# A change to a kernel

A Trainium2 kernel in raw Bass. Each change is traced through the code before it is run; then its result is given, and at the end why.

## The kernel

This version passes the check below. Parts that the changes do not touch are left out, as marked.

~~~python
from contextlib import ExitStack
import numpy as np
import concourse.bass as bass
from concourse import mybir
F32 = mybir.dt.float32
BF16 = mybir.dt.bfloat16
I32 = mybir.dt.int32
F32R = mybir.dt.float32r
ALU = mybir.AluOpType
ACT = mybir.ActivationFunctionType
AX = mybir.AxisListType
P = 128
NB = 16
GB = 4
NG = NB // GB
TG = GB * P
# ... lines 17 to 21 left out
HEADS, DK = 16, 8
HEAD_TILES = 4
VW = 32
HALF = P // 2
# ... lines 26 to 28 left out
MOE = {
# ... lines 30 to 33 left out
for _m in MOE.values():
    _m["NR"] = _m["E"] * _m["F"] // P
    _m["NC"] = _m["NR"] + _m["SH"] // P
    _m["EG"] = 4
SCALE_ROUTED = 2.5
LAG = 4
GATES, UPS, WEIGHTED, HIDDEN, BROADCAST = 2, 4, 3, 5, 6
# ... lines 41 to 54 left out
CONST = dict(ident=(P, P), causal=(P, P), up=(P, 2 * P), rowmask=(P, HEAD_TILES), low=(P, 2), sign=(P, 2))
def columns(table):
    at, n = {}, 0
    for name, (rows, cols) in table.items():
        at[name] = (rows, n, cols)
        n += cols
    return at, n
SMALL_AT, SMALL_N = columns(SMALL)
CONST_AT, CONST_N = columns(CONST)
class Place:
    def __init__(self):
        self.no, self.n0, self.r0, self.d0, self.k0 = {}, {}, {}, {}, {}
        n = r = d = k = 0
        for at, (p, m) in enumerate(MOE.items()):
            self.no[p], self.n0[p], self.r0[p], self.d0[p], self.k0[p] = NG * at, n, r, d, k
            n += NG * m["NC"]
            r += NG * m["NR"]
            d += NG * (m["NC"] - 1)
            k += NG * m["NR"] // m["PER"]
for _m in MOE.values():
    _m["PER"] = 2 if _m["F"] > P else 1
    _m["SHARED"] = _m["NC"] - _m["NR"]
    _m["CHUNKS"] = [_m["NR"] + i for i in range(_m["SHARED"])] + list(range(_m["NR"]))
PLACE = Place()
class Steps:
    def __init__(self, eng, sem):
        self.eng, self.sem, self.n = eng, sem, 0
# ... lines 82 to 87 left out
    def restart(self):
        if self.n:
            self.settle()
        self.eng.sem_clear(self.sem)
        self.n = 0
def build(nc, small_d, const_d, constb_d, x_d, ctx_d, mask_d, moe_d, out_d, wrow_d, phases=PHASES):
    last = NG * phases
    with ExitStack() as ctx:
        def sb(name, shape, dt=F32):
            return ctx.enter_context(nc.sbuf_tensor(name, shape, dt))
# ... lines 98 to 102 left out
        def sem(name):
            if name not in sems:
                sems[name] = ctx.enter_context(nc.semaphore(name))
            return sems[name]
        T = ctx.enter_context(nc.psum_tensor("T", [P, TG], F32))
        Y = ctx.enter_context(nc.psum_tensor("Y", [P, TG], F32))
        B = [ctx.enter_context(nc.psum_tensor(f"B{i}", [P, TG], F32)) for i in range(6)]
# ... lines 110 to 115 left out
        WCOLS = max(m["NC"] for m in MOE.values()) * P
        w_hi = [sb(f"{n}_hi", [P, WCOLS], F32R) for n in ("gate", "up", "down")]
        w_raw, w_lo = zip(*[two_views(f"{n}_lo", [P, WCOLS]) for n in ("gate", "up", "down")])
        def S(name, a=0, b=None):
            rows, at, cols = SMALL_AT[name]
            return small[0:rows, at + a:at + (cols if b is None else b)]
        def K(name):
            rows, at, cols = CONST_AT[name]
            return const[0:rows, at:at + cols]
# ... lines 125 to 138 left out
        shared, shared_r = two_views("shared", [P, 29 * TG])
        class Area:
            def __init__(self):
                self.at = 0
            def tile(self, shape, of=shared):
                n = int(np.prod(shape[1:]))
                a = of[0:shape[0], self.at:self.at + n]
                self.at += n
                assert self.at <= 29 * TG
                if len(shape) == 3:
                    a = a.rearrange("p (a b) -> p a b", a=shape[1])
                elif len(shape) == 4:
                    a = a.rearrange("p (a b c) -> p a b c", a=shape[1], b=shape[2])
                return a
# ... lines 153 to 164 left out
            nc.vector.tensor_scalar(var[:], mv[:, :, 1], LN_EPS, None, ALU.add).then_inc(sem("var_ready"), 1)
        def norm_apply(dve, g, s, h):
            dve.wait_ge(sem("rstd_ready"), s + 2)
            for j in range(GB):
                ins = nc.vector.tensor_scalar(xhat[h][:, j * P:(j + 1) * P], token_tile(g, j),
                                              mv[:, j, 0:1], rstd[:, j:j + 1], ALU.subtract, ALU.mult)
            ins.then_inc(sem("xhat_ready"), 1)
        def finish_dve(dve, g, s):
            dve.wait_ge(sem("yt_ready"), s)
            nc.vector.tensor_tensor(X[:, bass.ds(g * TG, TG)], X[:, bass.ds(g * TG, TG)], T[:],
                                    ALU.add).then_inc(sem("x_updated"), 1)
            dve.wait_ge(sem("x_updated"), s)
        def finish_pe(pe, s):
            pe.wait_ge(sem("xhat_t_ready"), s + 1)
            pe.wait_ge(sem("ysb_ready"), s)
            for j in range(GB):
                ins = nc.tensor.transpose(T[:, j * P:(j + 1) * P], ysb[:, j * P:(j + 1) * P], ident)
            ins.then_inc(sem("yt_ready"), 1)
        def norm_pe(pe, s, h):
            pe.wait_ge(sem("xhat_ready"), s + 1)
            if not isinstance(s, int) or s > 1:
                pe.wait_ge(sem("x_updated"), s - 1)
            elif s == 1:
                pe.wait_ge(sem("xhat_t_ready"), s)
            for j in range(GB):
                ins = nc.tensor.transpose(T[:, j * P:(j + 1) * P], xhat[h][:, j * P:(j + 1) * P], ident)
            ins.then_inc(sem("xt_ready"), 1)
        def norm_act(act, s, h):
            act.wait_ge(sem("xt_ready"), s + 1)
            nc.scalar.copy(xhat_t[h][:], T[:]).then_inc(sem("xhat_t_ready"), 1)
        def result_act(act, p, s):
            act.wait_ge(sem("y_ready"), s + 1)
            if not isinstance(s, int) or s > 0:
                act.wait_ge(sem("yt_ready"), s)
            nc.scalar.activation(ysb[:], Y[:], ACT.Identity, bias=ybias[:, p:p + 1],
                                 scale=tgate[:, p:p + 1]).then_inc(sem("ysb_ready"), 1)
        def weights_hi(act, p, g, which=(0, 1, 2)):
# ... lines 202 to 220 stand in the diff
            ins.then_inc(sem(f"w_lo{p}"), 1)
        def stages(eng, p, st=None):
            if st:
                st.restart()
            for g in range(NG):
                yield g, (g + NG - 1) % NG, (g + 1) % NG, g % 2
                if st:
                    st.restart()
        def pairs(eng, p, st=None):
            if st:
                st.restart()
            for r in range(NG // 2):
                yield 2 * r, 2 * r + 1, (2 * r + 2) % NG
                if st:
                    st.restart()
        area0 = Area()
        sm = [area0.tile([P, TG]) for i in range(2)]
        def p0_pe(pe):
            for g in range(NG):
                h = g % 2
                pe.wait_ge(sem(f"ctx_loaded{g}"), 16)
                if g >= 2:
                    pe.wait_ge(sem("p0_masked"), g - 1)
                for j in range(GB):
                    kt = CT[:, g * TG + j * P:g * TG + (j + 1) * P]
                    ins = nc.tensor.matmul(B[h][:, j * P:(j + 1) * P], kt, kt, start=True, stop=True)
                ins.then_inc(sem("p0_scores"), 1)
                if g > 0:
                    finish_pe(pe, g)
                pe.wait_ge(sem("p0_masked"), g + 1)
                pe.wait_ge(sem("xhat_ready"), g + 1)
                if g > 0:
                    pe.wait_ge(sem("ysb_ready"), g)
                for j in range(GB):
                    o, q = Y[:, j * P:(j + 1) * P], xhat[h][:, j * P:(j + 1) * P]
                    nc.tensor.matmul(o, q, sm[h][:, j * P:(j + 1) * P], start=True, stop=False)
                    ins = nc.tensor.matmul(o, q, ident, start=False, stop=True)
                ins.then_inc(sem("y_ready"), 1)
                norm_pe(pe, g + 1, 1 - h)
        def p0_dve(dve, st):
            for g in range(NG):
                h = g % 2
                st.restart()
# ... lines 264 to 266 left out
                nc.vector.tensor_tensor(
                    sm[h][:].rearrange("p (j t) -> p j t", j=GB),
                    B[h][:].rearrange("p (j t) -> p j t", j=GB),
                    K("causal").unsqueeze(1).to_broadcast([P, GB, P]), ALU.mult).then_inc(sem("p0_masked"), 1)
# ... lines 271 to 275 left out
        def p0_act(act):
            for g in range(NG):
                result_act(act, 0, g)
# ... lines 279 to 319 left out
        def setup_dve(dve, st):
            st.restart()
# ... lines 322 to 324 left out
            v.tensor_scalar(slots[:], S("slot_init"), S("slot_scale"), None, ALU.mult).then_inc(sem("setup_slots"), 1)
            dve.wait_ge(sem("setup_mm"), 1)
            for k, w in enumerate((wqh, wkc, wvc, wvo)):
                st.add(v.tensor_copy(w[:], B[2][:, k * P:(k + 1) * P]))
            for k, b in enumerate(("qb", "kb", "vb", "bo4", "bo5", "bo6")):
                st.add(v.tensor_tensor(bcols[:, k:k + 1], B[3][:, k:k + 1], S(b), ALU.add))
            st.add(v.tensor_tensor(brz[:], S("bih", 0, 2), S("bhh", 0, 2), ALU.add))
            st.add(v.tensor_scalar(rtau[:], S("tau"), -1.0, None, ALU.mult))
            st.add(v.tensor_scalar(minus_r[:], ident, -1.0, None, ALU.mult))
            st.settle()
            st.add(v.tensor_tensor(rtau[:], rtau[:], S("tau"), ALU.max))
            st.settle()
            st.add(v.tensor_scalar(rtau[:], rtau[:], 0.1, None, ALU.add))
            st.settle()
            st.add(v.reciprocal(rtau[:], rtau[:]))
            dve.wait_ge(sem("setup_mm"), 2)
            st.add(v.tensor_copy(hs_t[:], B[4][:, 0:SLOTS]))
            st.add(v.tensor_copy(mean_t[:], B[4][:, SLOTS:SLOTS + 1]))
            st.settle()
            v.engine_nop().then_inc(sem("setup_slots"), 2)
            dve.wait_ge(sem("setup_mm"), 3)
            st.add(v.tensor_tensor(b1x[:], B[5][0:SLOT_HID, 0:1], S("b1"), ALU.add))
            for c in range(2):
                st.add(v.tensor_scalar(gh_rz[:, c, :], B[5][:, SLOTS * (c + 1):SLOTS * (c + 2)],
                                       brz[:, c:c + 1], None, ALU.add))
            st.add(v.tensor_scalar(gh_n[:], B[5][:, 3 * SLOTS:4 * SLOTS], S("bhh", 2, 3), None, ALU.add))
            st.add(v.tensor_tensor(bcols[:, 6:7], B[4][:, P:P + 1], S("ob"), ALU.add))
            st.settle()
            for p, k in ((2, 6), (4, 3), (5, 4), (6, 5)):
                st.add(v.tensor_tensor(ybias[:, p:p + 1], bcols[:, k:k + 1], tgate[:, p:p + 1], ALU.mult))
            for p in (4, 6):
                for k in range(2):
                    st.add(v.tensor_scalar(b_low[p][:, k, :], S(f"b{'qk'[k]}{p}"), K("low")[:, k:k + 1], None, ALU.mult))
            st.add(v.tensor_scalar(mtmp[:], mask_i[:], 0, None, ALU.is_equal))
            st.settle()
            st.add(v.tensor_scalar(maskb[:], mtmp[:].unsqueeze(1).to_broadcast([P, GB, P]), MASKED, None, ALU.mult))
            st.settle()
            v.engine_nop().then_inc(sem("setup_done"), 1)
        area1 = Area()
# ... lines 364 to 371 stand in the diff
        route = {}
        for p, m in MOE.items():
            E, NGR = m["E"], m["E"] // m["EG"]
            t = dict(
                vals=sb(f"vals{p}", [P, GB, E + 8 - m["K"]]), rep=sb(f"rep{p}", [P, GB, 8]),
                work=sb(f"work{p}", [P, GB, E + 8 - m["K"]]), m8=sb(f"m8_{p}", [P, GB, 8]),
                msk=sb(f"msk{p}", [P, GB, E]), sig=sb(f"sig{p}", [P, GB, E]),
                w=sb(f"w{p}", [P, GB, E]), tot=sb(f"tot{p}", [P, GB]), rec=sb(f"rec{p}", [P, GB]),
                comb=sb(f"comb{p}", [P, GB, E]), r1=sb(f"r1_{p}", [P, GB, E]))
            if m["GK"]:
                t.update(
                    s=sb(f"s{p}", [P, GB * NGR, 4]), pair=sb(f"pair{p}", [P, GB * NGR, 6]),
                    gv=sb(f"gv{p}", [P, GB, NGR + 8 - m["GK"]]), grep=sb(f"grep{p}", [P, GB, 8]),
                    gwork=sb(f"gwork{p}", [P, GB, NGR + 8 - m["GK"]]), gm=sb(f"gm{p}", [P, GB, NGR]),
                    gz=sb(f"gz{p}", [P, GB, NGR]), ms=sb(f"ms{p}", [P, GB * NGR, 4]))
            route[p] = t
        def route_setup(st):
            for p, m in MOE.items():
                t = route[p]
                st.add(nc.vector.memset(t["vals"][:], LOWEST))
                st.add(nc.vector.memset(t["rep"][:], LOWEST))
                if m["GK"]:
                    st.add(nc.vector.memset(t["gv"][:], LOWEST))
                    st.add(nc.vector.memset(t["grep"][:], LOWEST))
            st.settle()
        def top_k(st, vals, m8, rep, work, k):
            for j in range(GB):
                st.add(nc.vector.max(out=m8[:, j, :], in_=vals[:, j, :]))
            st.settle()
            if k < 8:
                st.add(nc.vector.tensor_copy(rep[:, :, 0:k], m8[:, :, 0:k]))
                st.settle()
            else:
                rep = m8
            yield
            for j in range(GB):
                st.add(nc.vector.match_replace(out=work[:, j, :], in_to_replace=rep[:, j, :],
                                               in_values=vals[:, j, :], imm_value=TAKEN))
# ... lines 410 to 412 left out
        def normed(dve, st, t, E, factor, eps):
# ... lines 414 to 421 left out
            v.scalar_tensor_tensor(t["comb"][:], t["w"][:], factor, per_expert(t["rec"][:], E),
                                   ALU.mult, ALU.mult).then_inc(sem("comb_ready"), 1)
        def logits_of(p):
            return T[:, 0:GB * MOE[p]["E"]].rearrange("p (j e) -> p j e", j=GB)
        def route_top2(dve, st, p, g):
            m, t, v = MOE[p], route[p], nc.vector
            E, k = m["E"], PLACE.no[p] + g
# ... lines 429 to 433 left out
            v.tensor_tensor(t["r1"][:], t["vals"][:, :, 0:E], t["m8"][:, :, 0:1].to_broadcast([P, GB, E]),
                            ALU.subtract).then_inc(sem("shifted"), 1)
# ... lines 436 to 439 left out
            st.add(v.tensor_tensor(t["w"][:], t["sig"][:], t["msk"][:], ALU.mult))
            st.settle()
            yield from normed(dve, st, t, E, 1.0, 0.0)
        def route_groups(dve, st, p, g):
            m, t, v = MOE[p], route[p], nc.vector
            E, NGR = m["E"], m["E"] // m["EG"]
            dve.wait_ge(sem("logits_read"), PLACE.no[p] + g + 1)
# ... lines 447 to 449 left out
            at = 0
            for d in (1, 2, 3):
                st.add(v.tensor_tensor(t["pair"][:, :, at:at + 4 - d], t["s"][:, :, 0:4 - d],
                                       t["s"][:, :, d:4], ALU.add))
                at += 4 - d
# ... lines 455 to 465 left out
            st.add(v.tensor_tensor(t["ms"][:], t["s"][:], gm, ALU.mult))
            if fill:
                st.add(v.tensor_scalar(t["gz"][:], t["gm"][:], 1.0, -fill, ALU.subtract, ALU.mult))
# ... lines 469 to 480 left out
            st.add(v.tensor_tensor(t["w"][:], t["sig"][:], t["msk"][:], ALU.mult))
# ... lines 482 to 485 left out
        class When:
            def __init__(self, p):
                NC = MOE[p]["NC"]
                early = dict(xt=0, logits=3, result=6, turn=NC - 4)
                first = dict(xt=4, logits=6, result=8, turn=NC - 1)
                final = dict(xt=9, result=6)
                self.at = {}
                for g, table in enumerate((first, early, early, final)):
                    for what, i in table.items():
                        self.at[what, g * NC + i] = g
                    if g < NG - 1:
                        self.at["stats", g * NC + NC - 4] = g
                self.at["turn0", 2] = 0
            def group(self, what, n):
                return self.at.get((what, n))
        WHEN = {p: When(p) for p in MOE}
        def product(out, w, cols, hi, lo, start=True, stop=True):
            nc.tensor.matmul(out, w_hi[w][:, cols], lo, start=start, stop=False)
            nc.tensor.matmul(out, w_hi[w][:, cols], hi, start=False, stop=False)
            return nc.tensor.matmul(out, w_lo[w][:, cols], hi, start=False, stop=stop)
        def after_down(eng, p, n):
            g, i = divmod(n, MOE[p]["NC"])
            if i == MOE[p]["NC"] - 1:
                eng.wait_ge(sem("y_ready"), NG * p + g + 1)
            else:
                eng.wait_ge(sem("down_mm"), PLACE.d0[p] + n - g + 1)
        def moe_pe(pe, p):
            m, when, n0, k0 = MOE[p], WHEN[p], PLACE.n0[p], PLACE.no[p]
            NC, E = m["NC"], m["E"]
            pe.wait_ge(sem(f"w_lo{p}"), NG)
            def logits(g):
                pe.wait_ge(sem("xhat_t_ready"), NG * p + g + 1)
                for j in range(GB):
                    ins = nc.tensor.matmul(logits_of(p)[:, j, :], xhat_t[g % 2][:, j * P:(j + 1) * P], S(f"Wr{p}"),
                                           start=True, stop=True)
                ins.then_inc(sem("logits"), 1)
            def turn(g):
                pe.wait_ge(sem("comb_ready"), k0 + g + 1)
                for j in range(GB):
                    ins = nc.tensor.transpose(T[0:E, j * P:(j + 1) * P], route[p]["comb"][:, j, :], ident)
                ins.then_inc(sem("turned"), 1)
            def normed(g):
                pe.wait_ge(sem("xhat_ready"), NG * p + g + 1)
                for j in range(GB):
                    ins = nc.tensor.transpose(T[:, j * P:(j + 1) * P], xhat[g % 2][:, j * P:(j + 1) * P], ident)
                ins.then_inc(sem("xt_ready"), 1)
            def result(g):
                s = NG * p + g
                pe.wait_ge(sem("ysb_ready"), s)
                for j in range(GB):
                    ins = nc.tensor.transpose(T[:, j * P:(j + 1) * P], ysb[:, j * P:(j + 1) * P], ident)
                ins.then_inc(sem("yt_ready"), 1)
            logits(0)
            for n in range(NG * NC + LAG):
                if n < NG * NC:
                    g, i = divmod(n, NC)
                    if i == 0:
                        pe.wait_ge(sem("x_lo_ready"), k0 + g + 1)
                    at = m["CHUNKS"][i] * P
                    if n >= GATES:
                        pe.wait_ge(sem("sg_ready"), n0 + n - GATES + 1)
# ... lines 547 to 553 stand in the diff
                if g is not None:
                    turn(0)
                g = when.group("xt", n)
                if g is not None and NG * p + g + 1 < last:
                    if g == NG - 1:
                        pe.wait_ge(sem("x_updated"), NG * p + g)
                    else:
                        pe.wait_ge(sem("w_row_ready"), k0 + g + 1)
                    normed(g + 1)
                g = when.group("logits", n)
                if g is not None:
                    pe.wait_ge(sem("x_lo_ready"), k0 + g + 2)
                    logits(g + 1)
                g = when.group("result", n)
                if g is not None:
                    if g == NG - 1:
                        pe.wait_ge(sem("w_row_ready"), k0 + g + 1)
                    else:
                        pe.wait_ge(sem("logits_read"), k0 + g + 2)
                    result(g)
                g = when.group("turn", n)
                if g is not None:
                    pe.wait_ge(sem("x_updated"), NG * p + g)
                    turn(g + 1)
                c = n - LAG
                if c >= 0:
# ... lines 580 to 589 stand in the diff
            NC, E = m["NC"], m["E"]
            def scores(g):
                if m["GK"]:
                    act.wait_ge(sem("logits"), k0 + g + 1)
                    nc.scalar.activation(route[p]["sig"][:], logits_of(p), ACT.Sigmoid)\
                        .then_inc(sem("logits_read"), 1)
                else:
                    act.wait_ge(sem("shifted"), k0 + g + 1)
                    nc.scalar.activation(route[p]["sig"][:], route[p]["r1"][:], ACT.Exp)\
                        .then_inc(sem("exp_ready"), 1)
            def turned(g):
                act.wait_ge(sem("turned"), k0 + g + 1)
                if k0 + g:
                    act.wait_ge(sem("w_stored"), 16 * (k0 + g))
                nc.scalar.copy(w_row[0:E, :], T[0:E, :]).then_inc(sem("w_row_ready"), 1)
            act.wait_ge(sem("y_ready"), NG * p)
# ... lines 606 to 618 stand in the diff
                if g is not None and NG * p + g + 1 < last:
                    s = NG * p + g + 1
                    norm_act(act, s, s % 2)
                    if g < NG - 1:
                        nc.scalar.copy(x_hi[(g + 1) % 2], T[:]).then_inc(sem("x_hi_ready"), 1)
                g = when.group("logits", n - (1 if m["GK"] else 4))
                if g is not None:
                    scores(g + 1)
# ... lines 627 to 638 stand in the diff
            for k in range(PLACE.k0[p], PLACE.k0[p] + NG * m["NR"] // m["PER"]):
                LOADED[k] = LOADED.get(k - BROADCAST, 0) + 16 * max(1, P // m["F"])
        def tile_loaded(p, k):
            k += PLACE.k0[p]
            return sem(f"bcs_loaded{k % BROADCAST}"), LOADED[k]
        def moe_sp(sp, p):
            m, k0 = MOE[p], PLACE.no[p]
            NR, E, PER = m["NR"], m["E"], m["PER"]
            for g in range(NG):
                sp.wait_ge(sem("w_row_ready"), k0 + g + 1)
                sp.dma_start(wrow_d[k0 + g, 0:E, :], w_row[0:E, :]).then_inc(sem("w_stored"), 16)
                sp.wait_ge(sem("w_stored"), 16 * (k0 + g + 1))
                for r in range(NR // PER):
                    k = g * NR // PER + r
                    loaded, _ = tile_loaded(p, k)
                    if k >= BROADCAST:
                        sp.wait_ge(sem("sgw_ready"), PLACE.r0[p] + PER * (k - BROADCAST + 1))
                    to = bcs[(PLACE.k0[p] + k) % BROADCAST]
                    if m["F"] < P:
                        for half in range(2):
                            sp.dma_start(to[half * HALF:(half + 1) * HALF, :],
                                         wrow_d[k0 + g, 2 * r + half, :].partition_broadcast(HALF)).then_inc(loaded, 16)
                    else:
                        sp.dma_start(to, wrow_d[k0 + g, r, :].partition_broadcast(P)).then_inc(loaded, 16)
        def moe_pool(pool, p):
            m, when, n0 = MOE[p], WHEN[p], PLACE.n0[p]
            NC, NR, SHARED = m["NC"], m["NR"], m["SHARED"]
            gp = nc.gpsimd
            def power(s):
                pool.wait_ge(sem("var_ready"), s + 1)
                gp.tensor_tensor(rstd[:], var[:], minus_half[:], ALU.pow).then_inc(sem("rstd_ready"), 1)
            def apply(s, js):
                pool.wait_ge(sem("rstd_ready"), s + 2)
                for j in js:
                    ins = gp.tensor_scalar(xhat[s % 2][:, j * P:(j + 1) * P], token_tile(s % NG, j),
                                           mv[:, j, 0:1], rstd[:, j:j + 1], ALU.subtract, ALU.mult)
                if GB - 1 in js:
                    ins.then_inc(sem("xhat_ready"), 1)
            power(NG * p + 1)
            apply(NG * p + 1, range(GB))
            for n in range(NG * NC):
                g, i = divmod(n, NC)
                if i >= SHARED:
                    r = g * NR + i - SHARED
                    loaded, count = tile_loaded(p, r // m["PER"])
                    pool.wait_ge(loaded, count)
                    pool.wait_ge(sem("sg_ready"), n0 + n + 1)
                    if n >= WEIGHTED:
                        pool.wait_ge(sem("hh_ready"), n0 + n - WEIGHTED + 1)
                    gp.tensor_tensor(sgw[n % WEIGHTED], sg[n % WEIGHTED],
                                     bcs[(PLACE.k0[p] + r // m["PER"]) % BROADCAST], ALU.mult)\
                        .then_inc(sem("sgw_ready"), 1)
                s = NG * p + g + 2
                if g < NG - 1 and s < last:
                    if when.group("stats", n - 1) is not None:
                        power(s)
                    if when.group("stats", n - 2) is not None:
                        apply(s, (0, 1))
                    if when.group("stats", n - 3) is not None:
                        apply(s, (2, 3))
        def moe_dve(dve, st, p):
            m, when, n0, k0 = MOE[p], WHEN[p], PLACE.n0[p], PLACE.no[p]
            NC, NR, SHARED = m["NC"], m["NR"], m["SHARED"]
            st.restart()
            norm_stats(st, 1)
            dve.wait_ge(sem("x_hi_ready"), k0 + 1)
            nc.vector.tensor_tensor(x_lo[0], xhat_t[0][:], x_hi[0].bitcast(F32), ALU.subtract)\
                .then_inc(sem("x_lo_ready"), 1)
# ... lines 707 to 732 stand in the diff
                    nc.vector.tensor_tensor(x_lo[(g + 1) % 2], T[:], x_hi[(g + 1) % 2].bitcast(F32), ALU.subtract)\
                        .then_inc(sem("x_lo_ready"), 1)
                g = when.group("logits", n - 1)
                if g is not None:
                    pieces = routing(dve, st, p, g + 1)
                next(pieces, None)
                g = when.group("result", n)
                if g is not None:
                    finish_dve(dve, (g + NG - 1) % NG, NG * p + g)
                g = when.group("stats", n)
                if g is not None and NG * p + g + 2 < last:
                    norm_stats(st, (g + 2) % NG)
        area2 = Area()
        k2, q2, v2, pr2, pn2, pt2, aq2 = ([area2.tile([P, TG]) for i in range(2)] for _ in range(7))
        mx2, nb2, rs2, ri2 = ([sb(f"{n}{i}", [P, GB]) for i in range(2)] for n in ("mx2_", "nb2_", "rs2_", "ri2_"))
        SCALE2 = float(P) ** -0.5
        def tiles(j):
            return slice(j * P, (j + 1) * P)
        def p2_pe(pe):
            p, mm = 2, nc.tensor.matmul
            def kv(g, h):
                pe.wait_ge(sem("cg_ready"), g + 1)
                mm(B[3 * h][:], wkc[:], cg[h][:], start=True, stop=True).then_inc(sem("k_mm2"), 1)
                for j in range(GB):
                    ins = mm(B[3 * h + 1][:, tiles(j)], cg[h][:, tiles(j)], wvc[:], start=True, stop=True)
                ins.then_inc(sem("v_mm2"), 1)
            def q(g, h):
                pe.wait_ge(sem("xhat_t_ready"), NG * p + g + 1)
                mm(B[3 * h + 2][:], wqh[:], xhat_t[h][:], start=True, stop=True).then_inc(sem("q_mm2"), 1)
            def score(g, h):
                pe.wait_ge(sem("qk_ready2"), 2 * g + 2)
                for j in range(GB):
                    ins = mm(B[3 * h][:, tiles(j)], q2[h][:, tiles(j)], k2[h][:, tiles(j)], start=True, stop=True)
                ins.then_inc(sem("score_mm2"), 1)
            def turn(g, h):
                pe.wait_ge(sem("pn_ready2"), g + 1)
                pe.wait_ge(sem("v_ready2"), g + 1)
# ... lines 770 to 777 left out
            def result(g, h):
                pe.wait_ge(sem("aq_ready2"), g + 1)
                pe.wait_ge(sem("ysb_ready"), NG * p + g)
                mm(Y[:], S("oWT"), aq2[h][:], start=True, stop=True).then_inc(sem("y_ready"), 1)
# ... lines 782 to 799 left out
        def p2_act(act):
# ... lines 801 to 815 left out
            def turned(g, h):
                act.wait_ge(sem("pt_mm2"), g + 1)
                nc.scalar.copy(pt2[h][:], B[3 * h + 1][:]).then_inc(sem("pt_ready2"), 1)
            for a, b, _ in pairs(act, p):
# ... lines 820 to 831 left out
                result_act(act, p, s)
                weights_hi(act, 3, a, (2,))
                weights_hi(act, 3, b, (0,))
                result_act(act, p, s + 1)
                norm_act(act, s + 2, 0)
                weights_hi(act, 3, b, (1, 2))
        def p2_dve(dve, st):
# ... lines 839 to 844 left out
            def maxima(g, h):
# ... lines 846 to 848 left out
                v.tensor_scalar(nb2[h][:], mx2[h][:], -SCALE2, None, ALU.mult).then_inc(sem("nb_ready2"), 1)
            def normed(g, h):
# ... lines 851 to 853 left out
                v.tensor_tensor(js(pn2[h][:]), js(pr2[h][:]), ri2[h][:].unsqueeze(2).to_broadcast([P, GB, P]),
                                ALU.mult).then_inc(sem("pn_ready2"), 1)
# ... lines 856 to 875 left out
        qh = [area4.tile([P, TG], shared_r) for i in range(HEAD_TILES)]
        kh = [area4.tile([P, TG], shared_r) for i in range(HEAD_TILES)]
        k_each = [area4.tile([P, HEAD_TILES, TG], shared_r) for i in range(2)]
        hi_act = area4.tile([P, TG], shared_r)
        full_act = area4.tile([P, TG])
        low_dve = area4.tile([P, TG], shared_r)
# ... lines 882 to 903 left out
        def heads_pe(pe, p):
            mm = nc.tensor.matmul
            pe.wait_ge(sem("constb_loaded"), 16)
            def tile(g, s, h, x):
                kq, i = TILES[x]
                if x == 0:
                    pe.wait_ge(sem("cg_ready"), NG * (1 if p == 4 else 2) + g + 1)
                if x == 2:
                    pe.wait_ge(sem("xhat_t_ready"), s + 1)
                if x >= 4:
                    before = max(y for y in range(x) if BANK[y] == BANK[x])
                    pe.wait_ge(sem(f"parts{p}"), NT * g + before + 1)
                mm(B[BANK[x]][:], S(f"W{kq}{p}", i * P, (i + 1) * P), (cg if kq == "k" else xhat_t)[h][:],
                   start=True, stop=True).then_inc(sem(f"proj_mm{p}"), 1)
            def values(h):
# ... lines 919 to 921 left out
                if p == 6:
                    rows, at, _ = SMALL_AT["Wv6"]
                    for j in range(GB):
                        ins = mm(B[5][0:HALF, j * HALF:(j + 1) * HALF], cg[h][:, j * P:(j + 1) * P:2],
                                 small[:, at + HALF:at + P], start=True, stop=True)
# ... lines 927 to 930 left out
            for g, _, _, h in stages(pe, p):
                s = NG * p + g
                for t in range(NU + 6):
                    if t < NU:
                        j, a = UNITS[t]
                        w, cols = width(p, a), slice(j * P, (j + 1) * P, P // width(p, a))
# ... lines 937 to 966 left out
                    if 0 <= u < NU:
# ... lines 968 to 974 left out
                        for i in range(4 * w // P):
                            c = slice(i * P, (i + 1) * P)
# ... lines 977 to 999 left out
                    if t % 4 == 0 and a >= 0:
# ... lines 1001 to 1005 left out
                        for x in range(GB * width(p, a) // P):
                            ins = nc.tensor.transpose(Y[:, x * P:(x + 1) * P], os[:, x * P:(x + 1) * P], ident)
                        ins.then_inc(sem(f"ob_mm{p}"), 1)
                pe.wait_ge(sem(f"osb_ready{p}"), 4 * g + 4)
                if p == 6:
                    for y in range(2):
                        ins = mm(B[2][:, y * P:(y + 1) * P], K("up")[:, y * P:(y + 1) * P],
# ... lines 1013 to 1022 left out
                mm(Y[:], S(f"Wo{p}"), oT[:], start=True, stop=True).then_inc(sem("y_ready"), 1)
            pe.wait_ge(sem(f"parts{p}"), NT * (NG + 1))
            pe.wait_ge(sem(f"v_ready{p}"), NG + 1)
        def heads_act(act, p):
            def tile(g, x):
                kq, i = TILES[x]
                c = "qk".index(kq)
                act.wait_ge(sem(f"proj_mm{p}"), NT * g + x + 1)
                if x > 1:
                    act.wait_ge(sem(f"parts{p}"), NT * g + x - 1)
                nc.scalar.activation(hi_act[:], B[BANK[x]][:], ACT.Identity, bias=S(f"b{kq}{p}", i, i + 1))
                nc.scalar.activation(full_act[:], B[BANK[x]][:], ACT.Identity, scale=K("low")[:, c:c + 1],
                                     bias=b_low[p][:, c, i:i + 1]).then_inc(sem(f"hi_act{p}"), 1)
            for x in (1, 3, 5, 7):
                tile(0, x)
            for g, _, _, h in stages(act, p):
                s = NG * p + g
                for t in range(NU + 4):
                    a = (t - 7) // 4
                    if t >= 7 and (t - 7) % 4 == 0:
# ... lines 1043 to 1045 left out
                        nc.scalar.copy(os[:, 0:GB * width(p, a)], B[4 + a % 2][:, 0:GB * width(p, a)])\
# ... lines 1047 to 1060 left out
                    if 0 <= u < NU:
# ... lines 1062 to 1066 left out
                        nc.scalar.copy(pt[u % 2][:, 0:4 * w * w // P].rearrange("p (i q) -> p i q", q=w),
# ... lines 1068 to 1070 left out
                nc.scalar.copy(oT[:], B[3][:]).then_inc(sem(f"oT_ready{p}"), 1)
                tile(g + 1, 7)
                result_act(act, p, s)
            act.wait_ge(sem(f"parts{p}"), NT * (NG + 1))
        def heads_pool(pool, p, g, groups):
            for a in groups:
                cols = slice(0, TG, P // width(p, a))
# ... lines 1078 to 1080 left out
                for i in range(HEAD_TILES):
                    ins = nc.gpsimd.tensor_tensor(k_each[a % 2][:, i, cols], kh[a][:, cols].bitcast(F32),
                                                  K("rowmask")[:, i:i + 1].to_broadcast([P, TG * width(p, a) // P]),
                                                  ALU.mult)
                ins.then_inc(sem(f"k_each{p}"), 1)
        def heads_dve(dve, st, p):
            v = nc.vector
            def tile(g, x):
                kq, i = TILES[x]
                c = "qk".index(kq)
                out = (kh if kq == "k" else qh)[i]
                if x % 2:
                    dve.wait_ge(sem(f"hi_act{p}"), NT // 2 * g + x // 2 + 1)
                    ins = v.scalar_tensor_tensor(out[:], hi_act.bitcast(F32), K("sign")[:, c:c + 1], full_act[:],
                                                 ALU.mult, ALU.add)
                else:
                    dve.wait_ge(sem(f"proj_mm{p}"), NT * g + x + 1)
                    if x:
                        dve.wait_ge(sem(f"parts{p}"), NT * g + x - 1)
                    bias = S(f"b{kq}{p}", i, i + 1)
                    st.add(v.tensor_scalar(low_dve[:], B[BANK[x]][:], bias, K("low")[:, c:c + 1], ALU.add, ALU.mult))
                    st.settle()
                    ins = v.scalar_tensor_tensor(out[:], B[BANK[x]][:], bias, low_dve.bitcast(F32), ALU.add, ALU.subtract)
                ins.then_inc(sem(f"parts{p}"), 1)
# ... lines 1105 to 1116 left out
            for g, before, after, h in stages(dve, p, st):
                s = NG * p + g
                for t in range(NU + 6):
                    a = (t - 9) // 4
                    if t >= 9 and (t - 9) % 4 == 0:
                        c = coarse(p, a)
                        n = GB * width(p, a) // 32
                        back = Y[:, 0:n * 32].rearrange("p (n d) -> p n d", d=32)
# ... lines 1125 to 1128 left out
                        v.tensor_tensor(dst, back[:, :, 0:DK].rearrange("p (x i) d -> p x i d", i=HEAD_TILES),
                                        rden[:, 0:n].rearrange("p (x i) -> p x i", i=HEAD_TILES).unsqueeze(3)
                                        .to_broadcast([P, n // 4, 4, DK]), ALU.mult).then_inc(sem(f"osb_ready{p}"), 1)
                    if t >= NU and t < NU + 5:
                        tile(g + 1, t - NU)
                    if t >= NU:
                        continue
# ... lines 1136 to 1165 left out
        def p5_pe(pe):
# ... lines 1167 to 1200 left out
            def result(g, h):
                pe.wait_ge(sem("sv_ready5"), g + 1)
                pe.wait_ge(sem("ysb_ready"), NG * p + g)
                for j in range(GB):
                    ins = mm(Y[:, tiles(j)], sv5[h][:, tiles(j)], at5[h][:, tiles(j)], start=True, stop=True)
# ... lines 1206 to 1222 left out
        def p5_act(act):
# ... lines 1224 to 1231 left out
            def turned(g, h):
                act.wait_ge(sem("at_mm5"), g + 1)
                nc.scalar.copy(at5[h][:], B[3 * h][0:SLOTS, :]).then_inc(sem("at_ready5"), 1)
# ... lines 1235 to 1240 left out
            def slot_values(g, h):
                act.wait_ge(sem("sv_mm5"), g + 1)
                nc.scalar.copy(sv5[h][:], B[3 * h][0:SLOTS, :]).then_inc(sem("sv_ready5"), 1)
            for a, b, _ in pairs(act, p):
# ... lines 1245 to 1251 left out
                result_act(act, p, s)
                result_act(act, p, s + 1)
                norm_act(act, s + 2, 0)
        def p5_dve(dve, st):
# ... lines 1256 to 1260 left out
            def shift(g, h):
# ... lines 1262 to 1267 left out
                v.tensor_tensor(e5[h][:], lg5[h][:], m85[h][:, :, 0:1].to_broadcast([P, GB, SLOTS]), ALU.subtract)\
# ... lines 1269 to 1276 left out
            def weights(g, h):
                dve.wait_ge(sem("exp_ready5"), g + 1)
                st.add(v.tensor_tensor(al5[h][:], e5[h][:], wk5[h][:], ALU.mult))
# ... lines 1280 to 1284 left out
                v.tensor_tensor(al5[h][:], al5[h][:], rec5[h][:].unsqueeze(2).to_broadcast([P, GB, SLOTS]), ALU.mult)\
                    .then_inc(sem("al_ready5"), 1)
            def gathered(g, h):
# ... lines 1288 to 1292 left out
                v.tensor_tensor(gi5[h][:], B[3 * h + 2][:, 0:NS], ws5[h][:], ALU.mult).then_inc(sem("gi_ready5"), 1)
# ... lines 1294 to 1299 left out
            def candidate(g, h):
                dve.wait_ge(sem("rz_ready5"), g + 1)
                st.add(v.tensor_tensor(js(t5[h][:]), js(rz5[h][:, 0, :]), bs(gh_n[:]), ALU.mult))
                st.settle()
                v.tensor_tensor(t5[h][:], t5[h][:], B[3 * h + 2][:, 0:NS], ALU.add).then_inc(sem("nx_ready5"), 1)
            def new_state(g, h):
                dve.wait_ge(sem("n_ready5"), g + 1)
                st.add(v.tensor_tensor(js(hn5[h][:]), bs(hs_t[:]), js(n5[h][:]), ALU.subtract))
                st.settle()
                st.add(v.tensor_tensor(hn5[h][:], hn5[h][:], rz5[h][:, 1, :], ALU.mult))
# ... lines 1310 to 1333 left out
        def _(sp):
            for g in range(NG):
                c = slice(g * TG, (g + 1) * TG)
# ... lines 1337 to 1343 left out
            for p in MOE:
                if phases <= SPLIT_IN[p]:
                    continue
                if p > 1:
                    sp.wait_ge(sem("y_ready"), NG * SPLIT_IN[p])
                n = MOE[p]["NC"] * P // NG
                for g in range(NG):
                    for k in range(3):
                        sp.dma_start(w_raw[k][:, g * n:(g + 1) * n], moe_d[p][k][:, g * n:(g + 1) * n])\
# ... lines 1353 to 1356 left out
            for g in range(NG):
                sp.wait_ge(sem("x_updated"), last - NG + 1 + g)
                c = slice(g * TG, (g + 1) * TG)
# ... lines 1360 to 1364 left out
        def _(pool):
# ... lines 1366 to 1381 left out
            for p in range(1, phases):
                if p in (5, 7):
                    pool.wait_ge(sem(f"parts{p - 1}"), NT * (NG + 1))
                if p == 2:
# ... lines 1386 to 1393 left out
                    continue
                if p == 5:
# ... lines 1396 to 1401 left out
                    continue
                if p in MOE:
                    moe_pool(pool, p)
                    continue
# ... lines 1406 to 1486 left out
def packed(table, at, n, arrays):
    out = np.zeros((P, n), np.float32)
    for name, (rows, start, cols) in at.items():
# ... lines 1490 to 1496 left out
def constants():
    up = np.zeros((HALF, P), np.float32)
    for t in range(P):
        at = max((t + 0.5) * 0.5 - 0.5, 0.0)
        i0 = int(at)
        up[i0, t] += 1.0 - (at - i0)
        up[min(i0 + 1, HALF - 1), t] += at - i0
    up2 = np.zeros((2, HALF, 2, P), np.float32)
    up2[0, :, 0], up2[1, :, 1] = up, up
    rowmask = np.kron(np.eye(HEAD_TILES), np.ones((32, 1))).astype(np.float32)
    copy = np.arange(P) // DK % 4
    low = np.stack([copy >= 2, copy % 2 == 1], 1).astype(np.float32)
    return dict(ident=np.eye(P, dtype=np.float32), causal=np.triu(np.ones((P, P), np.float32)),
                up=up2.reshape(P, 2 * P), rowmask=rowmask, low=low, sign=1.0 - 2.0 * low)
# ... lines 1511 to 1576 left out
~~~

## The check

Each version is built for the chip and then run in the instruction-level simulator with its race detector on. The run must end, and the outputs must be finite and agree with the reference within bounds. A version can fail by a data race, a semaphore race, a deadlock, NaN or inf, wrong values, a read of memory that it has not written, or a refusal by the build. The simulator fills memory that was never written with NaN and refuses most reads of bytes that still belong to an earlier tile.

## Change 1, to the kernel above

~~~diff
--- before.py
+++ after.py
@@ -202,19 +202,21 @@
             n = MOE[p]["NC"] * P // NG
             act.wait_ge(sem(f"raw{p}"), 48 * (g + 1))
             for k in which:
+                if k == 2:
+                    continue
                 nc.scalar.copy(w_hi[k][:, bass.ds(g * n, n)], w_raw[k][:, bass.ds(g * n, n)])\
                     .then_inc(sem(f"w_hi{p}"), 1)
         def weights_lo(pool, p, g, h):
             n = MOE[p]["NC"] * P // NG
             if p == 7:
                 pool.wait_ge(sem(f"raw{p}"), 48 * (g + 1))
-                for k in range(3):
+                for k in range(2):
                     c = bass.ds(g * n, n)
                     nc.gpsimd.tensor_copy(w_hi[k][:, c], w_raw[k][:, c]).then_inc(sem(f"w_hi{p}"), 1)
-            pool.wait_ge(sem(f"w_hi{p}"), 3 * g + 3)
+            pool.wait_ge(sem(f"w_hi{p}"), 2 * g + 2)
             if p > 1:
                 nc.gpsimd.tensor_tensor(spare[:, h:h + 1], minus_half[:, 0:1], minus_half[:, 0:1], ALU.add)
-            for k in range(3):
+            for k in range(2):
                 c = bass.ds(g * n, n)
                 ins = nc.gpsimd.tensor_tensor(w_lo[k][:, c], w_raw[k][:, c], w_hi[k][:, c].bitcast(F32),
                                               ALU.subtract)
@@ -364,8 +366,7 @@
         sg = [area1.tile([P, TG]) for i in range(WEIGHTED)]
         sgw = [area1.tile([P, TG]) for i in range(WEIGHTED)]
         bcs = [area1.tile([P, TG]) for i in range(BROADCAST)]
-        hid_hi = [area1.tile([P, TG], shared_r) for i in range(HIDDEN)]
-        hid_lo = [area1.tile([P, TG], shared_r) for i in range(HIDDEN)]
+        hid = [area1.tile([P, TG]) for i in range(HIDDEN)]
         x_hi = [area1.tile([P, TG], shared_r) for i in range(2)]
         x_lo = [area1.tile([P, TG], shared_r) for i in range(2)]
         w_row = sb("w_row", [32, TG])
@@ -547,7 +548,7 @@
                     product(B[n % GATES][:], 0, slice(at, at + P), x_hi[g % 2], x_lo[g % 2])\
                         .then_inc(sem("gated_mm"), 1)
                     if n >= UPS:
-                        pe.wait_ge(sem("lo_ready"), n0 + n - UPS + 1)
+                        pe.wait_ge(sem("hh_ready"), n0 + n - UPS + 1)
                     product(B[GATES + n % UPS][:], 1, slice(at, at + P), x_hi[g % 2], x_lo[g % 2])\
                         .then_inc(sem("upper_mm"), 1)
                 g = when.group("turn0", n)
@@ -580,10 +581,10 @@
                     g, i = divmod(c, NC)
                     if i == 0:
                         pe.wait_ge(sem("ysb_ready"), NG * p + g)
-                    pe.wait_ge(sem("lo_ready"), n0 + c + 1)
+                    pe.wait_ge(sem("hh_ready"), n0 + c + 1)
                     at = m["CHUNKS"][i] * P
-                    product(Y[:], 2, slice(at, at + P), hid_hi[c % HIDDEN], hid_lo[c % HIDDEN],
-                            start=(i == 0), stop=(i == NC - 1))\
+                    nc.tensor.matmul(Y[:], w_raw[2][:, at:at + P], hid[c % HIDDEN],
+                                     start=(i == 0), stop=(i == NC - 1))\
                         .then_inc(sem("down_mm") if i < NC - 1 else sem("y_ready"), 1)
         def moe_act(act, p):
             m, when, n0, k0 = MOE[p], WHEN[p], PLACE.n0[p], PLACE.no[p]
@@ -606,13 +607,14 @@
             act.wait_ge(sem("xhat_t_ready"), NG * p + 1)
             nc.scalar.copy(x_hi[0], xhat_t[0][:]).then_inc(sem("x_hi_ready"), 1)
             scores(0)
-            for n in range(NG * NC + 1):
-                if n < NG * NC:
-                    g, i = divmod(n, NC)
-                    if i == LAG and g > 0:
-                        result_act(act, p, NG * p + g - 1)
-                    act.wait_ge(sem("gated_mm"), n0 + n + 1)
-                    nc.scalar.activation(sg[n % WEIGHTED], B[n % GATES][:], ACT.Silu).then_inc(sem("sg_ready"), 1)
+            for n in range(NG * NC):
+                g, i = divmod(n, NC)
+                if i == LAG and g > 0:
+                    result_act(act, p, NG * p + g - 1)
+                act.wait_ge(sem("gated_mm"), n0 + n + 1)
+                if n >= WEIGHTED:
+                    act.wait_ge(sem("hh_ready"), n0 + n - WEIGHTED + 1)
+                nc.scalar.activation(sg[n % WEIGHTED], B[n % GATES][:], ACT.Silu).then_inc(sem("sg_ready"), 1)
                 if n == m["SHARED"] + 1:
                     turned(0)
                 g = when.group("xt", n - 1)
@@ -627,12 +629,6 @@
                 g = when.group("turn", n - 1)
                 if g is not None:
                     turned(g + 1)
-                c = n - 1
-                if c >= 0:
-                    act.wait_ge(sem("hh_ready"), n0 + c + 1)
-                    if c >= HIDDEN:
-                        after_down(act, p, c - HIDDEN)
-                    nc.scalar.copy(hid_hi[c % HIDDEN], B[GATES + c % UPS][:]).then_inc(sem("hi_ready"), 1)
             result_act(act, p, NG * p + NG - 1)
         LOADED = {}
         for p, m in MOE.items():
@@ -707,26 +703,21 @@
             for _ in routing(dve, st, p, 0):
                 pass
             pieces = iter(())
-            for n in range(NG * NC + 1):
-                if n < NG * NC:
-                    g, i = divmod(n, NC)
-                    if i == 0:
-                        st.restart()
-                    if i < SHARED:
-                        dve.wait_ge(sem("sg_ready"), n0 + n + 1)
-                        part = sg[n % WEIGHTED]
-                    else:
-                        dve.wait_ge(sem("sgw_ready"), PLACE.r0[p] + g * NR + i - SHARED + 1)
-                        part = sgw[n % WEIGHTED]
-                    dve.wait_ge(sem("upper_mm"), n0 + n + 1)
-                    up = B[GATES + n % UPS]
-                    nc.vector.tensor_tensor(up[:], part, up[:], ALU.mult).then_inc(sem("hh_ready"), 1)
-                c = n - 1
-                if c >= 0:
-                    dve.wait_ge(sem("hi_ready"), n0 + c + 1)
-                    nc.vector.tensor_tensor(hid_lo[c % HIDDEN], B[GATES + c % UPS][:],
-                                            hid_hi[c % HIDDEN].bitcast(F32), ALU.subtract)\
-                        .then_inc(sem("lo_ready"), 1)
+            for n in range(NG * NC):
+                g, i = divmod(n, NC)
+                if i == 0:
+                    st.restart()
+                if i < SHARED:
+                    dve.wait_ge(sem("sg_ready"), n0 + n + 1)
+                    part = sg[n % WEIGHTED]
+                else:
+                    dve.wait_ge(sem("sgw_ready"), PLACE.r0[p] + g * NR + i - SHARED + 1)
+                    part = sgw[n % WEIGHTED]
+                dve.wait_ge(sem("upper_mm"), n0 + n + 1)
+                up = B[GATES + n % UPS]
+                if n >= HIDDEN:
+                    after_down(dve, p, n - HIDDEN)
+                nc.vector.tensor_tensor(hid[n % HIDDEN], part, up[:], ALU.mult).then_inc(sem("hh_ready"), 1)
                 g = when.group("xt", n - 1)
                 if g is not None and g < NG - 1:
                     dve.wait_ge(sem("x_hi_ready"), k0 + g + 2)
~~~

### Trace

1. Hunks in order.
- `weights_hi`: skips `k == 2`, so there are two `w_hi{p}` increments per group.
- `weights_lo`: `range(2)` twice, and the wait becomes `2 * g + 2`.
- area1: ten `hid_hi`/`hid_lo` tiles become five fp32 `hid` tiles; `x_hi` and `x_lo` move down.
- `moe_pe` up: `lo_ready` becomes `hh_ready`.
- `moe_pe` down: three products become one matmul of `w_raw[2]` and `hid`.
- `moe_act`: one trip fewer, a new `hh_ready` wait before Silu, the `hid_hi` copy and `hi_ready` gone.
- `moe_dve`: one trip fewer, `hid` written straight from `part * up`, `after_down` moved here, the `lo_ready` block gone.

2. Weight counts. Can `2 * g + 2` be met before both copies of group g? `weights_hi` issues `k` 0 and 1 only. The printed calls in `p2_act` go a:(2), b:(0), then b:(1, 2), so increments stay in group order; group 3 ends at 8 = 2·3+2. A call with `(2,)` only waits on `raw{p}`. For p = 7 the pool gives two increments per group itself. `ins.then_inc(sem(f"w_lo{p}"), 1)` still fires once per group, on k = 1, and PE still waits for NG = 4. The counts agree.

3. Does `w_raw[2]` hold raw weights when PE reads it? `w_raw, w_lo` are two views of one buffer. `w_lo[2]` used to overwrite it, but `range(2)` now leaves it alone. The writer is the DMA; each `weights_hi` call waits `raw{p}` for `48 * (g + 1)`, at g = 3 that is 192, every increment of twelve DMAs. The chain is raw, then ACT copy, then `w_hi` = 8, then pool, then `w_lo` = 4, then PE. For p = 7 the pool takes the raw wait itself. The Trainium skill's DMA page says only the full count means the data landed, and 192 is the full count.

4. Reload of `w_raw[2]`: SP waits `y_ready` at `NG * SPLIT_IN[p]`. PE's last down matmul of a phase carries `y_ready`, and the Trainium skill's TensorE page says matmuls complete in program order. A reload during a later phase therefore follows every read of the old columns. `SPLIT_IN` is left out; the prints in `p2_act` place p = 3 in phase 2, where the wait is 8 and phase 1 is finished.

5. Operand legality. `w_raw[2][:, at:at + P]` is [128,128] fp32, `hid` [128,512] fp32, output Y one 2 KiB bank. Both operands are fp32, like `mm(Y[:], S("oWT"), aq2[h][:], ...)`; the moving limit on the TensorE page is 128×512 for all dtypes. `start=(i == 0)` clears once per group and later chunks accumulate. The DVE multiply has one PSUM input (`up`) and one SBUF input. The result equals the three-term product to better precision.

6. `hid` reuse. DVE trip n writes `hid[n % 5]`. At n = 0..4 there is no wait; at n = 5 `after_down(dve, p, 0)` waits for down 0, the previous reader of slot 0. At n = NC+4, c = NC-1 has i = NC-1, so the wait is `y_ready >= NG*p + 1`, which that matmul increments. PE reads after `hh_ready >= n0 + c + 1`. Could DVE block itself? `upper_mm` n already requires PE trip n, while down n-5 is issued in PE trip n-1, so nothing new is demanded.

7. Up banks. PE writes `B[2 + n % 4]` at n after `hh_ready >= n0 + n - 3`, meaning trip n-4's multiply, now the only reader of that bank. The removed in-place write and both later reads are gone with their waits.

8. `sg` reuse: ACT formerly was held by the `hh_ready` wait in its copy. Now at n = 3 it waits `hh_ready >= n0 + 1`. For a shared chunk DVE reads `sg` in hh 0 itself; for a routed one the pool reads it, `sgw_ready` follows, and hh follows that. Slot n-3 is free in both cases.

9. Deadlock round ACT, DVE, PE, pool. Silu n needs hh n-3 and gated n; gated n needs Silu n-2; PE trip n needs hh n-4. All lags point backwards. The first routed hh needs `w_row_ready` from `turned(0)` at ACT n = SHARED+1, whose Silu needs hh SHARED-2, a shared chunk or none. Group turnover: ACT at n = g·NC+4 waits `y_ready` from down g·NC-1, issued in PE trip g·NC+3, which needs hh g·NC-1; Silu g·NC-1 is already done. PE trip g·NC+4 then waits `ysb_ready`, given by that ACT step. No cycle.

10. Routing. For a top-2 phase ACT runs `scores` at logits+4 after its Silu, which needs hh logits+1. DVE issues that hh before starting the routing pieces at trip logits+1. `exp_ready` cannot be starved.

11. Lost last trips. Which events used n = NG·NC? The latest on ACT is the final `xt`: key 3·NC+9, handled at n = 3·NC+10, needing NC ≥ 11 now. The MOE sizes are left out. The table leaves routing only trips 4 to NC-4 in an early group, with several yields in the grouped routing, which points to NC above 10. DVE acts on `xt` only for g < 3; its final `result` is at 3·NC+6. This stays a small unknown.

12. Orders that may have leaned on removed waits. `x_hi` rewrite by ACT follows `xt_ready`, and PE in order has finished group g-1's reads and had waited `x_lo_ready`. The `x_lo` rewrite follows `x_hi_ready`. `sig` rewrite for grouped routing follows `logits`, which PE issues after `x_lo_ready`, itself a DVE step after the older routing. `w_row` has `w_stored`; `ysb` has `yt_ready`. `mv` follows `upper_mm`, behind PE's `xhat_ready` wait.

13. Moved tiles. `hid` sits at slots 12–16, `x_hi` 17–18, `x_lo` 19–20; total 21 of 29. area4's `full_act` (17) and `low_dve` (18) now overlap `x_hi`. Entering phase 4, both writers wait `proj_mm4`, after all of PE's phase 3 reads; DVE's reads of `x_hi` precede `x_lo_ready`, which PE awaited. Entering phase 7, ACT has waited `parts6` at `NT * (NG + 1)` and `y_ready >= 28` before `x_hi[0]`. area2 ends at slot 13, overlapping of the moved tiles only `hid[0]` and `hid[1]`; entering phase 3, phase 2's PE readers of these two slots precede `upper_mm`. The area4 tiles at 19 and up are not printed.

14. Weighing. No fault is established. The riskiest new access is PE's read of `w_raw[2]`, closed by `act.wait_ge(sem(f"raw{p}"), 48 * (g + 1))` through `w_hi` and `w_lo`; next is `hid` reuse, closed by `after_down(dve, p, n - HIDDEN)`. Remaining doubt lies in NC and in unseen users of the moved slots. The forecast is a pass.

Verdict before the run: it passes the check (chance of passing: 87 in 100).

### Result

The version passed the check. It also gave the right result on a Trainium2 chip.

## Why change 1 passed

A near version failed with a data race:

~~~text
RaceCondition: Single-core race (core 0)
READ(shared) without proper synchronization with prior op WRITE(shared) which is Activation instruction #28, but this READ is only synchronized with Activation instructions through #26.
Prior Instruction I-1737 : ACT Activation wait:S[gated_mm]>=4 out=[dt.float32@shared_set:[[14848, 128], [1, 512]]] in=[dt.float32@B1_set:[[512, 128], [1, 512]], 0, 1, 0] func=ActivationFunctionType.Silu  update:S[sg_ready]++1
[cut]
~~~

From that version to this one (the hunks that bear on the fault; one other is left out):

~~~diff
--- before.py
+++ after.py
@@ -609,10 +609,11 @@
             scores(0)
             for n in range(NG * NC):
-                if True:
-                    g, i = divmod(n, NC)
-                    if i == LAG and g > 0:
-                        result_act(act, p, NG * p + g - 1)
-                    act.wait_ge(sem("gated_mm"), n0 + n + 1)
-                    nc.scalar.activation(sg[n % WEIGHTED], B[n % GATES][:], ACT.Silu).then_inc(sem("sg_ready"), 1)
+                g, i = divmod(n, NC)
+                if i == LAG and g > 0:
+                    result_act(act, p, NG * p + g - 1)
+                act.wait_ge(sem("gated_mm"), n0 + n + 1)
+                if n >= WEIGHTED:
+                    act.wait_ge(sem("hh_ready"), n0 + n - WEIGHTED + 1)
+                nc.scalar.activation(sg[n % WEIGHTED], B[n % GATES][:], ACT.Silu).then_inc(sem("sg_ready"), 1)
                 if n == m["SHARED"] + 1:
                     turned(0)
~~~

The easiest place to break was the reuse of `sg`. Its `WEIGHTED` = 3 slots are refilled by Silu on ACT and read by DVE for shared chunks or by Pool for routed ones.

In the kernel before the change, ACT's `hid_hi` copy waited `hh_ready` at `n0 + c + 1`. So before Silu 3, ACT had already waited for hh 1, and slot 0 was free. Removing the copy removes that order, because nothing that PE waits for before trip 3's `gated_mm` increment includes the multiply of trip 0.

The passing version restores the order with `act.wait_ge(sem("hh_ready"), n0 + n - WEIGHTED + 1)`. At n = 3 that is hh_ready >= 1. DVE reads `sg` in that multiply, or Pool has read it before `sgw_ready` releases the multiply.

The near version lacks this wait. Its message names a Silu with `gated_mm` >= 4, which is n = 3 when n0 = 0, writing 512 columns of `shared` at offset 0, which is `sg[0]`. A read was ordered only after ACT instructions through #26, while this write is #28. The message does not name the reader; it is likely the DVE or Pool read of trip 0's slot. The rule, that a slot's rewrite must wait for its last reader, comes from the message and the code.

The trace in hindsight. The forecast was right. Step 8 decided it: it noted that ACT was formerly held by the `hh_ready` wait in its copy, and recounted the new wait as hh_ready >= n0 + 1 at n = 3, for shared and routed chunks alike. Step 4 rested on the left-out `SPLIT_IN`, step 11 on the left-out MOE sizes (NC at least 11), and step 13 took area4 to begin with `qh`, though the lines above it are left out. The pass shows no fault from any of these in the simulated run.

To carry over. When a change removes a copy that carried a semaphore wait, list every buffer which that wait also protected, and check that the engine refilling each one still waits for its last reader.
